# A change to a kernel

A Trainium2 kernel in Tile for eight cores. Each change is traced through the code before it is run; then its result is given, and at the end why.

## The inputs

From the reference program:

~~~python
kernel_name = 'mk_conv_preact_d1_conv_nchw8_9882b9'
_drawn_inputs = setup_float32
def setup_float32(seed: int = 0):
    np.random.seed(seed)
    _w = jnp.asarray
    def _rec_inputs():
        import jax
        import jax.numpy as jnp
        _gk = jax.random.key(0)
        x = -0.000125 + 0.9999 * jax.random.normal(jax.random.fold_in(_gk, 1), (32, 8, 256, 512), jnp.float32)
        return x
    x = _rec_inputs()
    def _L0_conv_setup():
        import jax, jax.numpy as jnp
        import numpy as np
        T, B, N, D = (32, 8, 256, 512)
        TAU = 2.0
        VTH = 1.0
        ALPHA = 4.0
        def _spike(v):
            s = jax.nn.sigmoid(ALPHA * v)
            return s + jax.lax.stop_gradient((v > 0).astype(v.dtype) - s)
        key = jax.random.key(0)
        k0, k1, k2 = jax.random.split(key, 3)
        scale = 1.0 / np.sqrt(D)
        return {'x': jax.random.normal(k0, (T, B, N, D), jnp.float32), 'tr_mx': jnp.zeros((B, N, D), jnp.float32), 'W_lif': jax.random.normal(k1, (D, D), jnp.float32) * scale, 'b_lif': jnp.zeros((D,), jnp.float32), 'W_rec': jax.random.normal(k2, (D, D), jnp.float32) * scale, 'b_rec': jnp.zeros((D,), jnp.float32)}
    _L0_conv_all = _L0_conv_setup()
    _L0_conv_in = {k: v for k, v in _L0_conv_all.items() if k in ('tr_mx', 'W_lif', 'b_lif', 'W_rec', 'b_rec', )}
    del _L0_conv_all
    return {
        "x": x,
        "L0_conv_tr_mx": _L0_conv_in["tr_mx"],
        "L0_conv_W_lif": _L0_conv_in["W_lif"],
        "L0_conv_b_lif": _L0_conv_in["b_lif"],
        "L0_conv_W_rec": _L0_conv_in["W_rec"],
        "L0_conv_b_rec": _L0_conv_in["b_rec"],
    }
def setup_float32(seed=0):
    import zlib
    import numpy as np
    out = dict(_drawn_inputs(seed))
    spreads = {'L0_conv_tr_mx': (0.0, 0.587), 'L0_conv_b_lif': (0.0, 0.1), 'L0_conv_b_rec': (0.0, 0.1)}
    factors = {}
    for name, (base, spread) in spreads.items():
        noise = np.random.default_rng([zlib.crc32(name.encode()), seed]).standard_normal(out[name].shape)
        drawn = base * np.exp(spread * noise) if base else spread * noise
        out[name] = jnp.asarray(drawn.astype(out[name].dtype))
    for name, factor in factors.items():
        out[name] = (out[name] * factor).astype(out[name].dtype)
    return out
def setup_inputs():
    return {k: jnp.asarray(v).astype(jnp.bfloat16) for k, v in setup_float32(0).items()}
~~~

## The kernel

This version passes the check below.

~~~python
import ml_dtypes
import numpy as np
from concourse import bass, mybir
from concourse.libnrt import (
    PhysicalAddress,
    get_dma_mask_from_physical,
    logical_to_physical_core_id,
)
A = mybir.AluOpType
AF = mybir.ActivationFunctionType
ET = mybir.EngineType
BF = mybir.dt.bfloat16
F32 = mybir.dt.float32
T, B, N, D = 32, 8, 256, 512
NARM = 256
RING = 5
EARLY = 12
CHUNK = 2
BATCHES = [1, 1] + [2] * 15
LOCAL = 6
POW = 2
OUTSTANDING = 2
LEAD = 7
XT = 18
def input_shard_spec():
    return {
        "x": (None, ("core_a", "core_b"), None, None),
        "L0_conv_tr_mx": (("core_a", "core_b", "hbm"), None, None),
    }
def _consts():
    c = np.zeros((128, 40), np.float32)
    c[:, 0:32] = 2.0 ** np.arange(32)[None, :]
    c[:, 32] = 1.0
    c[65, 33] = -1.0
    return c
def _constb():
    c = np.zeros((128, 384), np.float32)
    c[:, 0:128] = np.eye(128)
    c[:, [128 + 64, 128 + 65, 128 + 96]] = -1.0
    c[:, [256 + 0, 256 + 32]] = 1.0
    return c.astype(ml_dtypes.bfloat16)
def _sel():
    s = np.zeros((8, 8, 128), np.float32)
    for r in range(8):
        s[r, 2 * (r // 2) : 2 * (r // 2) + 2, :] = 1.0 / (2 * N * D)
    return s.reshape(64, 128)
def kernel(tc, ins, outs):
    nc = tc.nc
    x, out = ins["x"], outs[0]
    consts = nc.inline_tensor(_consts(), name="gn_consts")
    constb = nc.inline_tensor(_constb(), name="gn_constb")
    seld = nc.inline_tensor(_sel(), name="gn_sel")
    batch_of, starts = {}, []
    t0 = 0
    for j, n in enumerate(BATCHES):
        starts.append(t0)
        for t in range(t0, t0 + n):
            batch_of[t] = j
        t0 += n
    with (
        tc.tile_pool(name="const", bufs=1) as cp,
        tc.tile_pool(name="work", bufs=2) as wp,
        tc.tile_pool(name="pst", bufs=1, space=bass.MemoryType.PSUM) as pst,
        tc.tile_pool(name="ps1", bufs=2, space=bass.MemoryType.PSUM) as ps1,
        tc.tile_pool(name="ps2", bufs=2, space=bass.MemoryType.PSUM) as ps2,
        tc.tile_pool(name="pss", bufs=1, space=bass.MemoryType.PSUM) as pss,
    ):
        ring = [cp.tile([128, 8, 2 * D], BF, name=f"ring{i}") for i in range(RING)]
        recvs = {j: cp.tile([8, 2 * n], F32, name=f"recv{j}") for j, n in enumerate(BATCHES) if starts[j] >= LOCAL}
        xs, xo = {}, {}
        cst = cp.tile([128, 40], F32, name="cst")
        onesn = cp.tile([128, 128], F32, name="onesn")
        half = cp.tile([128, 32], F32, name="half")
        cbf = cp.tile([128, 384], BF, name="cbf")
        sel = cp.tile([8, 128], F32, name="sel")
        wlh = [cp.tile([128, 2, D], BF, name=f"wl{k}") for k in range(2)]
        wl = [wlh[k // 2][:, k % 2, :] for k in range(4)]
        ones1 = cp.tile([128, 1], BF, name="ones1")
        both0 = cp.tile([128, 2, 2 * D], BF, name="both0")
        wr = cp.tile([128, 4, D], BF, name="wr")
        bl = cp.tile([1, D], BF, name="bl")
        br = cp.tile([128, 2, D], BF, name="br")
        lst = cp.tile([128, D], BF, name="lst")
        warm = wp.tile([128, 512], BF, name="warm", tag="ja", bufs=1)
        ident = cbf[:, 0:128]
        mem = cp.tile([128, 2 * D], BF, name="mem", tag="xx", bufs=XT)
        for t in range(T):
            if t < EARLY:
                xs[t] = cp.tile([128, 2 * D], BF, name=f"x{t}", tag="xx", bufs=XT)
            else:
                xs[t] = cp.tile([128, 2 * D], BF, name=f"x{t}")
        chunks = [list(range(t, min(T, t + CHUNK))) for t in range(EARLY, T, CHUNK)]
        def load_x(t):
            src = x[t, bass.ds(own, 1)].rearrange("o (p q) d -> p (o q d)", q=2)
            nc.sync.dma_start(out=xs[t][:], in_=src)
        def load_other(t):
            src = x[t, bass.ds(1 - own, 1)].rearrange("o (p q) d -> p (o q d)", q=2)
            xo[t] = wp.tile([128, 2 * D], BF, name=f"xo{t}", tag="xo", bufs=4)
            nc.sync.dma_start(out=xo[t][:], in_=src)
        with (
            tc.collective(
                replica_groups=[list(range(8))],
                shared_outs=[r[:] for r in ring] + [r[:] for r in recvs.values()] + [xs[t][:] for t in range(EARLY, T)],
                sems=len(recvs) + 2 * RING + 2 + len(chunks),
            ) as cc,
            tc.manual_schedule(),
        ):
            sems = list(cc.sems)
            st_sems = {j: sems.pop() for j in recvs}
            arr_sems = [sems.pop() for _ in range(RING)]
            credits = [sems.pop() for _ in range(RING)]
            fed = [sems.pop() for _ in chunks]
            told = sems.pop()
            arr_half = sems.pop()
            parts = {}
            negm, rstd, rs2, R = {}, {}, {}, {}
            def part(j, o=""):
                if (j, o) not in parts:
                    parts[j, o] = cp.tile([128, 2 * BATCHES[j]], F32, name=f"part{o}{j}")
                return parts[j, o]
            def add_up(t, src, o="", on_dve=False):
                j = batch_of[t]
                i = t - starts[j]
                p = part(j, o)[:, i : i + 1]
                if on_dve:
                    jd = wp.tile([128, 2 * D], BF, name="jd", bufs=1)
                    nc.vector.tensor_scalar(jd[:], src[:], 1.0, 0.0, op0=A.mult, op1=A.add, accum_out=p)
                else:
                    ja = wp.tile([128, 2 * D], BF, name="ja", bufs=1)
                    nc.scalar.activation(ja[:], src[:], AF.Identity, accum_out=p)
            def sum_other(t):
                j = batch_of[t]
                i = t - starts[j]
                sums = pss.tile([128, 1], F32, name="sums", tag="st")
                for c in range(8):
                    nc.tensor.matmul(
                        sums[:], xo[t][:, c * 128 : (c + 1) * 128], ones1[:], start=(c == 0), stop=(c == 7)
                    )
                nc.vector.tensor_copy(part(j, "o")[:, i : i + 1], sums[:])
            def square_up(t, src, o=""):
                j = batch_of[t]
                n, i = BATCHES[j], t - starts[j]
                ja = wp.tile([128, 2 * D], BF, name="ja", bufs=1)
                nc.scalar.activation(ja[:], src[:], AF.Square, accum_out=part(j, o)[:, n + i : n + i + 1])
            def stats_send(j):
                n = BATCHES[j]
                loc = pss.tile([1, 2 * n], F32, name="loc", tag="st")
                nc.tensor.matmul(loc[:], cst[:, 32:33], part(j)[:], start=True, stop=True)
                mine = cp.tile([1, 2 * n], F32, name=f"mine{j}")
                nc.scalar.copy(mine[:], loc[:])
                inc = cc.remote_dma_broadcast_einops(
                    recvs[j][:], mine[:], remote_sem=st_sems[j], repeat="R p f -> S (R p) f"
                )
                cc.wait_inc(st_sems[j], inc, acquire=[recvs[j][:]])
            def stats_finish(j):
                n, s0 = BATCHES[j], starts[j]
                tot = pss.tile([128, 2 * n], F32, name="tot", tag="st")
                if s0 < LOCAL:
                    nc.tensor.matmul(tot[:], onesn[:], part(j)[:], start=True, stop=False)
                    nc.tensor.matmul(tot[:], onesn[:], part(j, "o")[:], start=False, stop=True)
                else:
                    nc.tensor.matmul(tot[:], sel[:], recvs[j][:], start=True, stop=True)
                ms = cp.tile([128, 2 * n], F32, name=f"ms{j}")
                m, e2 = ms[:, 0:n], ms[:, n : 2 * n]
                nm = cp.tile([128, n], F32, name=f"nm{j}")
                ve = cp.tile([128, n], F32, name=f"ve{j}")
                rd = cp.tile([128, n], F32, name=f"rd{j}")
                r2 = cp.tile([128, n], F32, name=f"r2{j}")
                sd = cp.tile([128, n], F32, name=f"sd{j}")
                rr = cp.tile([128, n], BF, name=f"rr{j}")
                for i in range(n):
                    t = s0 + i
                    negm[t] = nm[:, i : i + 1]
                    rstd[t] = rd[:, i : i + 1]
                    rs2[t] = r2[:, i : i + 1]
                    R[t] = rr[:, i : i + 1]
                nc.vector.tensor_copy(ms[:], tot[:])
                yield
                nc.vector.scalar_tensor_tensor(ve[:], m, -1.0, m, op0=A.mult, op1=A.mult)
                nc.vector.tensor_scalar(nm[:], m, -1.0, None, op0=A.mult)
                yield
                nc.vector.tensor_tensor(ve[:], ve[:], e2, op=A.add)
                nc.vector.tensor_copy(rr[64:128, :], ms[64:128, 0:n])
                yield
                nc.vector.tensor_scalar(ve[:], ve[:], 0.0, 1e-5, op0=A.max, op1=A.add)
                nc.vector.tensor_tensor(rr[96:128, :], ms[96:128, 0:n], rr[96:128, :], op=A.subtract)
                if s0 < POW:
                    nc.gpsimd.tensor_tensor(rd[:], ve[:], half[:, 0:n], op=A.pow)
                    yield
                    nc.vector.tensor_tensor(rr[0:64, :], ve[0:64, :], rd[0:64, :], op=A.mult)
                    nc.vector.tensor_tensor(sd[:], ve[:], rd[:], op=A.mult)
                    nc.vector.tensor_tensor(r2[:], rd[:], cst[:, s0 : s0 + n], op=A.mult)
                else:
                    nc.scalar.activation(sd[:], ve[:], AF.Sqrt)
                    yield
                    nc.vector.tensor_copy(rr[0:64, :], sd[0:64, :])
                    nc.vector.reciprocal(rd[:], sd[:])
                    yield
                    nc.vector.tensor_tensor(r2[:], rd[:], cst[:, s0 : s0 + n], op=A.mult)
                nc.vector.tensor_tensor(rr[32:64, :], sd[32:64, :], rr[32:64, :], op=A.subtract)
            pending = []
            def small(k=1):
                for _ in range(k):
                    while pending:
                        try:
                            next(pending[0])
                            break
                        except StopIteration:
                            pending.pop(0)
            half_a, half_b = range(2), range(2, 4)
            xT, xm, p1, g = {}, {}, {}, {}
            state = {}
            def transposed(block):
                pt = pst.tile([128, 4, 256], BF, name="pt")
                for k in range(4):
                    for q in range(2):
                        a = q * D + k * 128
                        nc.tensor.transpose(pt[:, k, q * 128 : (q + 1) * 128], block(slice(a, a + 128)), ident)
                return pt
            def first(t):
                if t == 0:
                    pt = transposed(lambda c: both0[:, bass.ds(own_pe, 1), c].rearrange("p o f -> p (o f)"))
                else:
                    pt = transposed(lambda c: xs[t][:, c])
                xT[t] = cp.tile([128, 4, 256], BF, name=f"xT{t}", tag="xx", bufs=XT)
                i = t - starts[batch_of[t]]
                total = part(batch_of[t])[:, i : i + 1]
                if t == 0:
                    nc.vector.tensor_copy(xT[t][:], pt[:])
                elif t == 1:
                    nc.vector.tensor_scalar(xT[t][:], pt[:], 1.0, 0.0, op0=A.mult, op1=A.add, accum_out=total)
                else:
                    nc.scalar.activation(xT[t][:], pt[:], AF.Identity, accum_out=total)
            def center(t):
                xm[t] = wp.tile([128, 4, 256], BF, name="xm")
                if t == 0:
                    nc.gpsimd.tensor_scalar(xm[t][:], xT[t][:], negm[t], None, op0=A.add)
                    return
                nc.scalar.activation(xm[t][:], xT[t][:], AF.Identity, bias=negm[t])
            def shifted(t):
                src = xs[t][:]
                if t == 0:
                    src = both0[:, bass.ds(own_pool, 1), :].rearrange("p o f -> p (o f)")
                nc.gpsimd.tensor_tensor(xs[t][:], src, br[:].rearrange("p q d -> p (q d)"), op=A.add)
            def product_raw(t, part=range(4)):
                if t not in p1:
                    p1[t] = ps1.tile([128, 4, 256], F32, name="p1")
                for e in part:
                    for k in range(4):
                        nc.tensor.matmul(
                            p1[t][:, e, :],
                            wl[k][:, e * 128 : (e + 1) * 128],
                            xT[t][:, k, :],
                            start=(k == 0 and e % 2 == 0),
                            stop=False,
                        )
            def product_bias(t):
                for e in range(4):
                    nc.tensor.matmul(
                        p1[t][:, e, :],
                        lst[:, e * 128 : (e + 1) * 128],
                        R[t].broadcast_to([128, 256]),
                        start=False,
                        stop=(e % 2 == 1),
                    )
            def charge(t):
                Y = wp.tile([128, 4, 256], F32, name="Y", bufs=1)
                nc.vector.scalar_tensor_tensor(Y[:], p1[t][:], rs2[t], state["u"][:], op0=A.mult, op1=A.add)
                state["Y"] = Y
            def gate(t):
                g[t] = wp.tile([128, 4, 256], BF, name="g")
                nc.vector.scalar_tensor_tensor(
                    g[t][:], state["Y"][:], float(2.0 ** (t + 1)), xm[t][:], op0=A.is_le, op1=A.mult
                )
            def reset(t):
                u = wp.tile([128, 4, 256], F32, name="u", bufs=1)
                nc.vector.scalar_tensor_tensor(
                    u[:], state["Y"][:], float(2.0 ** (t + 1)), state["Y"][:], op0=A.is_le, op1=A.mult
                )
                state["u"] = u
            p2s = {}
            def second(t, halves=range(2)):
                for q in halves:
                    p2 = ps2.tile([128, D], F32, name="p2")
                    for k in range(4):
                        nc.tensor.matmul(
                            p2[:], g[t][:, k, q * 128 : (q + 1) * 128], wr[:, k, :], start=(k == 0), stop=(k == 3)
                        )
                    p2s[t, q] = p2
            def final(t, q):
                nc.vector.scalar_tensor_tensor(
                    ring[t % RING][:, 0, q * D : (q + 1) * D],
                    p2s.pop((t, q))[:],
                    rstd[t],
                    xs[t][:, q * D : (q + 1) * D],
                    op0=A.mult,
                    op1=A.add,
                )
            def phys(lg, r, par):
                return PhysicalAddress.from_phys(logical_to_physical_core_id(lg - lg % 8 + r, par, trn_type="TRN2"))
            def engines_for(me, peers):
                masks = {i: get_dma_mask_from_physical(me.phys, peers[i].phys) for i in range(1, 8)}
                engs = {}
                for i in sorted(masks, key=lambda i: bin(masks[i]).count("1")):
                    engs[i] = next(e for e in range(16) if masks[i] >> e & 1 and e not in engs.values())
                return engs
            feeds = {c + 4: c for c in range(len(chunks))}
            def ship(t, half=None):
                s, nxt = t % RING, (t + 1) % RING
                slot = ring[s][:] if half is None else ring[s][:, :, half * D : (half + 1) * D]
                arrived = arr_half if half == 0 else arr_sems[s]
                for arm in tc.SwitchCoreId([ET.Pool], n=NARM):
                    lg, par = arm.logical, arm.node_id_4 & 1
                    r = lg % 8
                    peers = [phys(lg, i, par) for i in range(8)]
                    c = feeds.get(t)
                    if c is not None and r == 1:
                        mask = get_dma_mask_from_physical(arm.pa.phys, peers[0].phys)
                        for i in chunks[c]:
                            cc.remote_dma(
                                xs[i][:],
                                xo[i][:],
                                remote_sem=fed[c],
                                pid=peers[0].pnc,
                                routing_id=peers[0].rid,
                                dma_engine_mask=mask,
                            )
                    if c is not None and r == 0:
                        mask = get_dma_mask_from_physical(peers[1].phys, arm.pa.phys)
                        cc.wait_inc(
                            fed[c], len(chunks[c]) * bin(mask).count("1"), acquire=[xs[i][:] for i in chunks[c]]
                        )
                    if r != 0:
                        mask = get_dma_mask_from_physical(arm.pa.phys, peers[0].phys)
                        if t >= RING:
                            cc.wait_inc(credits[s], 1, block_collective=True)
                        cc.remote_dma(
                            slot[:, r, :],
                            slot[:, 0, :],
                            remote_sem=arrived,
                            pid=peers[0].pnc,
                            routing_id=peers[0].rid,
                            dma_engine_mask=mask,
                        )
                    else:
                        if half == 0:
                            cc.wait_entry_barrier(synchronizes=[ring[s][:]])
                        if RING <= t + 1 < T:
                            engs = engines_for(arm.pa, peers)
                            cc.remote_sem_update(
                                credits[nxt],
                                pid=peers[1].pnc,
                                routing_id=peers[1].rid,
                                dma_engine_mask=1 << engs[1],
                                release=[ring[nxt][:]],
                                local_sem=told,
                            )
                            cc.remote_dma_fused(
                                [
                                    bass.RemoteDMATransfer(
                                        dma_engine_mask=1 << engs[i],
                                        srcs=[],
                                        dsts=[
                                            bass.Dst(None, rid=peers[i].rid, pnc=peers[i].pnc, write_sem=credits[nxt].sem)
                                        ],
                                        alu_op=bass.HOSTGEN_ALU_COPY,
                                    )
                                    for i in range(2, 8)
                                ],
                                local_sem=told,
                            )
                        if t == T - 1:
                            cc.wait_inc(told, 7 * (T - RING), block_collective=True)
                        tot = sum(bin(get_dma_mask_from_physical(p.phys, peers[0].phys)).count("1") for p in peers[1:])
                        cc.wait_inc(arrived, tot, acquire=[slot])
            pieces = []
            def store(t, half=None):
                slot = ring[t % RING][:]
                dst = out[t].rearrange("b (p q) d -> p b (q d)", q=2)
                with tc.If(pid == 0):
                    for i in range(2 if half is None else 1):
                        if half is None:
                            part = (slice(None), slice(4 * i, 4 * i + 4), slice(None))
                        else:
                            part = (slice(None), slice(None), slice(half * D, half * D + D))
                        if len(pieces) >= OUTSTANDING:
                            nc.sync.keepalive_nop([nc.sync.lower_ap(pieces[-OUTSTANDING])])
                        nc.sync.dma_start(out=dst[part], in_=slot[part])
                        pieces.append(dst[part])
            wld = ins["L0_conv_W_lif"][:, :].rearrange("(h k p) e -> h p k e", p=128, k=2)
            nc.scalar.dma_start(out=cbf[:], in_=constb[:, :])
            for i in range(2):
                nc.sync.dma_start(out=both0[:, i, :], in_=x[0, i].rearrange("(p q) d -> p (q d)", q=2))
            for k in range(2):
                nc.scalar.dma_start(out=wlh[k][:], in_=wld[k])
            nc.sync.dma_start(out=mem[:], in_=ins["L0_conv_tr_mx"][0].rearrange("(p q) d -> p (q d)", q=2))
            nc.gpsimd.dma_start(out=cst[:], in_=consts[:, :])
            nc.gpsimd.dma_start(out=bl[:], in_=ins["L0_conv_b_lif"][:].rearrange("(o d) -> o d", o=1))
            pid = nc.sync.partition_id()
            own = pid % 2
            own_pe = nc.tensor.partition_id() % 2
            own_pool = nc.gpsimd.partition_id() % 2
            nc.vector.memset(warm[:], 0.0)
            nc.vector.memset(onesn[:], 1.0 / (2 * N * D))
            nc.vector.memset(half[:], -0.5)
            nc.vector.memset(ones1[:], 1.0)
            wact = cp.tile([128, 8], F32, name="wact")
            nc.vector.memset(wact[:], 0.0)
            nc.scalar.activation(wact[:], wact[:], AF.Sqrt)
            load_x(1)
            load_other(1)
            nc.sync.dma_start(out=wr[:], in_=ins["L0_conv_W_rec"][:, :].rearrange("(k p) e -> p k e", p=128))
            nc.sync.dma_start(
                out=br[:],
                in_=ins["L0_conv_b_rec"][:].rearrange("(o q d) -> o q d", o=1, q=1).broadcast_to([128, 2, D]),
            )
            load_x(2)
            load_other(2)
            load_x(3)
            load_other(3)
            nc.sync.dma_start(out=sel[:], in_=seld[bass.ds(pid * 8, 8), :])
            load_x(4)
            load_other(4)
            for t in range(5, EARLY):
                load_x(t)
            wps = ps2.tile([128, D], F32, name="p2")
            for i in range(5):
                nc.tensor.matmul(wps[:], warm[:, 0:128], warm[:], start=True, stop=True)
            add_up(0, both0[:, 0, :], "", True)
            square_up(0, both0[:, 0, :])
            add_up(0, both0[:, 1, :], "o", True)
            first(0)
            square_up(0, both0[:, 1, :], "o")
            rows = ps2.tile([128, D], F32, name="p2")
            nc.tensor.matmul(rows[:], cbf[0:1, 256:384], bl[:], start=True, stop=False)
            fin = stats_finish(0)
            for k in range(4):
                nc.tensor.matmul(rows[:], cbf[:, 128:256], wl[k], start=False, stop=(k == 3))
                if k == 1:
                    for _ in range(4):
                        next(fin)
            rowh = wp.tile([128, D], BF, name="rowh", tag="jd", bufs=1)
            nc.scalar.copy(rowh[:], rows[:])
            nc.vector.scalar_tensor_tensor(lst[:], rowh[:], cst[:, 33:34], rows[:], op0=A.mult, op1=A.add)
            for _ in fin:
                pass
            center(0)
            product_raw(0, half_a)
            memt = transposed(lambda c: mem[:, c])
            u0 = wp.tile([128, 4, 256], F32, name="u", bufs=1)
            nc.scalar.activation(u0[:], memt[:], AF.Copy)
            state["u"] = u0
            product_raw(0, half_b)
            product_bias(0)
            square_up(1, xs[1])
            square_up(1, xo[1], "o")
            def paced(t):
                if t < 3 or t - 3 >= len(chunks):
                    return
                c = chunks[t - 3]
                nc.sync.keepalive_nop([nc.sync.lower_ap(xm[t][:])])
                with tc.If(pid != 0):
                    for i in c:
                        load_x(i)
                for i in c:
                    xo[i] = wp.tile([128, 2 * D], BF, name=f"xo{i}", tag="xo", bufs=4)
                with tc.If(pid == 1):
                    for i in c:
                        nc.sync.dma_start(out=xo[i][:], in_=x[i, 0].rearrange("(p q) d -> p (q d)", q=2))
            def ship_out(t, half=None):
                ship(t, half)
                store(t, half)
            def finish(t):
                pending.append(stats_finish(batch_of[t]))
                small()
            def square_own(*ts):
                for t in ts:
                    if t < T:
                        square_up(t, xs[t])
            def square_other(t):
                square_up(t, xo[t], "o")
            def take(*ts):
                for t in ts:
                    if t < T:
                        first(t)
            def tell(t):
                if t < T and t >= LOCAL and (t == T - 1 or batch_of[t + 1] != batch_of[t]):
                    stats_send(batch_of[t])
            add_up(1, xo[1], "o", True)
            charge(0)
            first(1)
            gate(0)
            finish(1)
            shifted(0)
            product_raw(1, half_a)
            second(0, [0])
            small(3)
            square_up(2, xs[2])
            square_up(2, xo[2], "o")
            reset(0)
            center(1)
            final(0, 0)
            ship_out(0, 0)
            small(9)
            product_raw(1, half_b)
            product_bias(1)
            take(2)
            second(0, [1])
            sum_other(2)
            shifted(1)
            square_own(3)
            square_other(3)
            charge(1)
            gate(1)
            final(0, 1)
            ship_out(0, 1)
            take(3)
            product_raw(2, half_a)
            sum_other(3)
            finish(2)
            second(1, [0])
            small(3)
            shifted(2)
            square_own(4)
            center(2)
            take(4)
            product_raw(2, half_b)
            reset(1)
            small(9)
            product_bias(2)
            final(1, 0)
            second(1, [1])
            square_other(4)
            load_other(5)
            charge(2)
            final(1, 1)
            ship_out(1)
            sum_other(4)
            product_raw(3)
            product_bias(3)
            shifted(3)
            square_own(5)
            take(5)
            square_other(5)
            gate(2)
            sum_other(5)
            second(2)
            reset(2)
            center(3)
            final(2, 0)
            finish(4)
            shifted(4)
            take(6)
            square_own(6)
            charge(3)
            small(1)
            final(2, 1)
            ship_out(2)
            paced(3)
            product_raw(4)
            take(7)
            gate(3)
            small(2)
            square_own(7)
            center(4)
            second(3, [0])
            tell(7)
            reset(3)
            small(9)
            product_bias(4)
            second(3, [1])
            final(3, 0)
            shifted(5)
            take(8)
            square_own(8)
            charge(4)
            final(3, 1)
            ship_out(3)
            paced(4)
            product_raw(5)
            product_bias(5)
            take(9)
            square_own(9)
            gate(4)
            second(4)
            tell(9)
            center(5)
            reset(4)
            final(4, 0)
            shifted(6)
            take(10)
            square_own(10)
            charge(5)
            final(4, 1)
            ship_out(4)
            paced(5)
            finish(6)
            product_raw(6)
            take(11)
            small(2)
            gate(5)
            small()
            second(5)
            center(6)
            square_own(11)
            reset(5)
            take(12)
            square_own(12)
            tell(11)
            small(9)
            product_bias(6)
            final(5, 0)
            shifted(7)
            for t in range(6, T):
                if t + 2 < T and starts[batch_of[t + 2]] == t + 2:
                    pending.append(stats_finish(batch_of[t + 2]))
                    steps = (1, 1, 2)
                else:
                    steps = (1, 9, 0)
                charge(t)
                small(steps[0])
                final(t - 1, 1)
                small(steps[1])
                ship_out(t - 1)
                paced(t)
                if t + 1 < T:
                    product_raw(t + 1)
                    product_bias(t + 1)
                if t + 2 < T:
                    shifted(t + 2)
                take(t + LEAD)
                square_own(t + LEAD)
                gate(t)
                second(t)
                if t + 1 < T:
                    center(t + 1)
                tell(t + LEAD)
                small(steps[2])
                reset(t)
                final(t, 0)
            final(T - 1, 1)
            ship_out(T - 1)
~~~

## The check

Each version is built for the chip and then run in the instruction-level simulator with its race detector on. The run must end, and the outputs must be finite and agree with the reference within bounds. A version can fail by a data race, a semaphore race, a deadlock, NaN or inf, wrong values, a read of memory that it has not written, or a refusal by the build. The simulator fills memory that was never written with NaN and refuses most reads of bytes that still belong to an earlier tile. Tile gives a tile its slot at its first write; tiles of one tag take their slots in the order in which the code first writes them, while other ready work may be reordered; a deadlock over slots is found when the kernel is built.

## Change 1, to the kernel above

~~~diff
--- before.py
+++ after.py
@@ -128,15 +128,19 @@
                 else:
                     ja = wp.tile([128, 2 * D], BF, name="ja", bufs=1)
                     nc.scalar.activation(ja[:], src[:], AF.Identity, accum_out=p)
-            def sum_other(t):
-                j = batch_of[t]
-                i = t - starts[j]
-                sums = pss.tile([128, 1], F32, name="sums", tag="st")
-                for c in range(8):
+            def sum_both(j):
+                n = BATCHES[j]
+                sums = pss.tile([128, n], F32, name="sums", tag="st")
+                todo = [(i, src[starts[j] + i], c) for i in range(n) for src in (xs, xo) for c in range(8)]
+                for k, (i, src, c) in enumerate(todo):
                     nc.tensor.matmul(
-                        sums[:], xo[t][:, c * 128 : (c + 1) * 128], ones1[:], start=(c == 0), stop=(c == 7)
+                        sums[:, i : i + 1],
+                        src[:, c * 128 : (c + 1) * 128],
+                        ones1[:],
+                        start=(k == 0),
+                        stop=(k == len(todo) - 1),
                     )
-                nc.vector.tensor_copy(part(j, "o")[:, i : i + 1], sums[:])
+                nc.vector.tensor_copy(part(j)[:, 0:n], sums[:])
             def square_up(t, src, o=""):
                 j = batch_of[t]
                 n, i = BATCHES[j], t - starts[j]
@@ -228,7 +232,9 @@
                 if t == 0:
                     nc.vector.tensor_copy(xT[t][:], pt[:])
                 elif t == 1:
-                    nc.vector.tensor_scalar(xT[t][:], pt[:], 1.0, 0.0, op0=A.mult, op1=A.add, accum_out=total)
+                    nc.vector.tensor_copy(xT[t][:], pt[:])
+                elif t < LOCAL:
+                    nc.scalar.activation(xT[t][:], pt[:], AF.Copy)
                 else:
                     nc.scalar.activation(xT[t][:], pt[:], AF.Identity, accum_out=total)
             def center(t):
@@ -242,11 +248,11 @@
                 if t == 0:
                     src = both0[:, bass.ds(own_pool, 1), :].rearrange("p o f -> p (o f)")
                 nc.gpsimd.tensor_tensor(xs[t][:], src, br[:].rearrange("p q d -> p (q d)"), op=A.add)
-            def product_raw(t, part=range(4)):
+            def product_raw(t, part=range(4), ks=range(4)):
                 if t not in p1:
                     p1[t] = ps1.tile([128, 4, 256], F32, name="p1")
                 for e in part:
-                    for k in range(4):
+                    for k in ks:
                         nc.tensor.matmul(
                             p1[t][:, e, :],
                             wl[k][:, e * 128 : (e + 1) * 128],
@@ -391,9 +397,9 @@
             nc.scalar.dma_start(out=cbf[:], in_=constb[:, :])
             for i in range(2):
                 nc.sync.dma_start(out=both0[:, i, :], in_=x[0, i].rearrange("(p q) d -> p (q d)", q=2))
-            for k in range(2):
-                nc.scalar.dma_start(out=wlh[k][:], in_=wld[k])
-            nc.sync.dma_start(out=mem[:], in_=ins["L0_conv_tr_mx"][0].rearrange("(p q) d -> p (q d)", q=2))
+            nc.scalar.dma_start(out=wlh[0][:], in_=wld[0])
+            nc.sync.dma_start(out=wlh[1][:], in_=wld[1])
+            nc.scalar.dma_start(out=mem[:], in_=ins["L0_conv_tr_mx"][0].rearrange("(p q) d -> p (q d)", q=2))
             nc.gpsimd.dma_start(out=cst[:], in_=consts[:, :])
             nc.gpsimd.dma_start(out=bl[:], in_=ins["L0_conv_b_lif"][:].rearrange("(o d) -> o d", o=1))
             pid = nc.sync.partition_id()
@@ -404,6 +410,8 @@
             nc.vector.memset(onesn[:], 1.0 / (2 * N * D))
             nc.vector.memset(half[:], -0.5)
             nc.vector.memset(ones1[:], 1.0)
+            for j in range(1, len(BATCHES) - len(recvs)):
+                nc.vector.memset(part(j, "o")[:, 0 : BATCHES[j]], 0.0)
             wact = cp.tile([128, 8], F32, name="wact")
             nc.vector.memset(wact[:], 0.0)
             nc.scalar.activation(wact[:], wact[:], AF.Sqrt)
@@ -424,35 +432,39 @@
             for t in range(5, EARLY):
                 load_x(t)
             wps = ps2.tile([128, D], F32, name="p2")
-            for i in range(5):
-                nc.tensor.matmul(wps[:], warm[:, 0:128], warm[:], start=True, stop=True)
+            def busy(n):
+                for _ in range(n):
+                    nc.tensor.matmul(wps[:], warm[:, 0:128], warm[:], start=True, stop=True)
+            busy(6)
             add_up(0, both0[:, 0, :], "", True)
             square_up(0, both0[:, 0, :])
             add_up(0, both0[:, 1, :], "o", True)
             first(0)
             square_up(0, both0[:, 1, :], "o")
+            busy(4)
             rows = ps2.tile([128, D], F32, name="p2")
             nc.tensor.matmul(rows[:], cbf[0:1, 256:384], bl[:], start=True, stop=False)
             fin = stats_finish(0)
-            for k in range(4):
+            for k in range(2):
+                nc.tensor.matmul(rows[:], cbf[:, 128:256], wl[k], start=False, stop=False)
+            product_raw(0, ks=(0, 1))
+            for _ in range(4):
+                next(fin)
+            for k in range(2, 4):
                 nc.tensor.matmul(rows[:], cbf[:, 128:256], wl[k], start=False, stop=(k == 3))
-                if k == 1:
-                    for _ in range(4):
-                        next(fin)
             rowh = wp.tile([128, D], BF, name="rowh", tag="jd", bufs=1)
             nc.scalar.copy(rowh[:], rows[:])
             nc.vector.scalar_tensor_tensor(lst[:], rowh[:], cst[:, 33:34], rows[:], op0=A.mult, op1=A.add)
             for _ in fin:
                 pass
             center(0)
-            product_raw(0, half_a)
+            square_up(1, xs[1])
             memt = transposed(lambda c: mem[:, c])
             u0 = wp.tile([128, 4, 256], F32, name="u", bufs=1)
             nc.scalar.activation(u0[:], memt[:], AF.Copy)
             state["u"] = u0
-            product_raw(0, half_b)
+            product_raw(0, ks=(2, 3))
             product_bias(0)
-            square_up(1, xs[1])
             square_up(1, xo[1], "o")
             def paced(t):
                 if t < 3 or t - 3 >= len(chunks):
@@ -486,12 +498,14 @@
             def tell(t):
                 if t < T and t >= LOCAL and (t == T - 1 or batch_of[t + 1] != batch_of[t]):
                     stats_send(batch_of[t])
-            add_up(1, xo[1], "o", True)
             charge(0)
             first(1)
+            sum_both(1)
             gate(0)
+            busy(3)
             finish(1)
             shifted(0)
+            take(2)
             product_raw(1, half_a)
             second(0, [0])
             small(3)
@@ -499,43 +513,39 @@
             square_up(2, xo[2], "o")
             reset(0)
             center(1)
+            small(9)
             final(0, 0)
             ship_out(0, 0)
-            small(9)
             product_raw(1, half_b)
             product_bias(1)
-            take(2)
             second(0, [1])
-            sum_other(2)
             shifted(1)
             square_own(3)
             square_other(3)
             charge(1)
-            gate(1)
+            take(3)
             final(0, 1)
             ship_out(0, 1)
-            take(3)
-            product_raw(2, half_a)
-            sum_other(3)
+            sum_both(2)
             finish(2)
+            gate(1)
+            product_raw(2)
             second(1, [0])
             small(3)
             shifted(2)
             square_own(4)
             center(2)
-            take(4)
-            product_raw(2, half_b)
             reset(1)
             small(9)
             product_bias(2)
+            second(1, [1])
+            take(4)
             final(1, 0)
-            second(1, [1])
             square_other(4)
             load_other(5)
             charge(2)
             final(1, 1)
             ship_out(1)
-            sum_other(4)
             product_raw(3)
             product_bias(3)
             shifted(3)
@@ -543,8 +553,8 @@
             take(5)
             square_other(5)
             gate(2)
-            sum_other(5)
             second(2)
+            sum_both(3)
             reset(2)
             center(3)
             final(2, 0)
~~~

### Trace

1. The hunks, in order.
 - `sum_other` becomes `sum_both(j)`: one PSUM tile `sums` of [128, n], tag `st`; it sums `xs` and `xo` and copies to `part(j)[:, 0:n]`.
 - `first`: t = 1 uses a plain copy, t = 2 to 5 use `AF.Copy`, with no accumulator.
 - `product_raw` gains `ks`.
 - Weight and `mem` loads change queues.
 - Memsets of `part(j, "o")[:, 0:n]` are added.
 - The warm-up loop becomes `busy(n)`, called with 6, 4 and 3; it reads `warm` (tag `ja`) and writes `wps` (tag `p2`).
 - `rows`, `fin` and `product_raw(0, ...)` are interleaved anew; `square_up(1, xs[1])` moves earlier.
 - In the hand schedule, `take`, `gate`, `second`, `small` and the sums are moved.

2. `sum_both`: do sources and columns exist when read? BATCHES starts 1, 1, 2, 2, so batch 1 is t = 1, batch 2 is t = 2, 3 and batch 3 is t = 4, 5. `xs[1..5]` and `xo[1..5]` are all loaded before their sums (`load_other(5)` precedes `sum_both(3)`). `shifted(t)` overwrites `xs[t]` with bias added: `shifted(1)` follows `sum_both(1)`, `shifted(2)` follows `sum_both(2)`, and `shifted(4)` follows `sum_both(3)`. Every sum sees raw data.

3. Does the second column accumulate properly with one start? For n = 2 there are 32 matmuls into one bank. k = 0 starts, column 0 takes 16, and column 1 begins at k = 16 without start. The Trainium skill's PSUM page says a first matmul clears the bits of the whole 2 KiB bank and that a later one overwrites where a bit is clear. Column 1's bit is clear, so its first matmul overwrites. Correct.

4. Totals. `stats_finish` for starts below 6 adds `part(j)` and `part(j, "o")`. The first now holds own plus other in its sum columns. The second must be zero there: `len(BATCHES) - len(recvs)` is 17 - 13 = 4, so the memsets cover j = 1, 2, 3. Square columns still come from `square_up` with both names. Batch 0 keeps `add_up` for both. `first` drops its accumulator for exactly t = 1 to 5, so nothing overwrites the sums. t = 6 and later keep it.

5. `product_raw(0, ks=(0, 1))` followed by `ks=(2, 3)`: a p1 tile is 4 KiB, two banks, with e = 0, 1 in the first. Start comes at e = 0, k = 0 and e = 2, k = 0. e = 1 overwrites on clear bits; the second call never has k = 0, so it only adds. The tile is made once, because of `if t not in p1`. Closed.

6. Tag `xx`, 18 slots. First writes: `mem`, x1 to x11 (12 so far), xT0, xT1, x0 from `shifted(0)`, xT2, xT3, xT4: 18. xT5 takes the slot freed when the `mem` transposes end; xT6 can take x1's, whose last reader `final(1, 1)` precedes `take(6)`. `take(2)` still comes after `shifted(0)`, so the order of first writes is kept.

7. Tag `p2`, two slots: `wps` and `rows`. The third tile is written in `second(0, [0])`. `wps` is now last written by `busy(3)`, which the code puts before `second(0, [0])` on the same engine. The slot is free in time.

8. Tag `ja`, one slot. The tile is made by `warm = wp.tile([128, 512], BF, name="warm", tag="ja", bufs=1)` and takes the slot at `nc.vector.memset(warm[:], 0.0)`. The next tile of this tag is `ja` in `square_up`, also `bufs=1`, first written by `square_up(0, both0[:, 0, :])`. Before the change, all five readers of `warm` stood ahead of that call. When is `warm` finished now? `busy` reads `warm[:, 0:128]` and `warm[:]` at three places: `busy(6)` before the first square, `busy(4)` after `first(0)`, and `busy(3)` after `gate(0)`.

9. `busy(4)` alone: TensorE reaches it after the `first(0)` transposes, which need `both0`, `cbf` and `pt` but nothing that ScalarE computes. The first square would merely wait. No cycle from this one.

10. `busy(3)`: on TensorE it stands behind the `stats_finish(0)` matmul `nc.tensor.matmul(tot[:], onesn[:], part(j)[:], start=True, stop=False)`, which reads all of `part(0)`, square column included. That column is written only by `square_up(0, both0[:, 0, :])`, through the same activation that writes `ja`. So the square waits for the `ja` slot, the slot waits for `busy(3)`, `busy(3)` waits in TensorE order for the `tot` matmul, and that matmul waits for the square. The cycle is closed with the numbers 1 slot, 2 tiles.

11. Can anything break that cycle? By data alone `busy(3)` depends only on `warm` and `wps`, so a scheduler free to hoist it ahead of the `tot` matmul would let it go. The block is under `tc.manual_schedule()`, and the hand-placed `small` and `busy` calls only make sense if each engine keeps the written order. What that call permits is not printed, which leaves some doubt. Under the written order there is no way out, and the diff does not touch the `warm` line.

12. Remaining places. Tag `xo`, four slots: xo5 reuses xo1's, read last by `sum_both(1)` and the earlier square, both ahead of `load_other(5)`. xo12 and xo13 follow the sums of xo2 and xo3. `gate(1)` after `sum_both(2)` still precedes `second(1, [0])` and `reset(1)`; the single `Y` is rewritten by `charge(2)` only later. `final(0, 0)` after `small(9)` needs `rstd[0]` and `xs[0]`, both ready. p1 for t = 2 reuses the slot read by `charge(0)`. Tag `st`: `sums` is copied out before `tot` is written, in both engines' order. `AF.Copy` already serves `u0` from PSUM.

13. Weighing: the arithmetic, sums and PSUM flags hold. The fault met first is the single `ja` slot, kept by `warm` until a matmul that itself waits on the first `ja` writer. It does not depend on timing, and it should appear as a slot deadlock while the kernel is built, before any value is computed.

Verdict before the run: it deadlocks (chance of passing: 12 in 100).

### Result

The version deadlocked.

~~~text
concourse.bass_interp.DeadlockException: Deadlock detected!
Tile ja_241 (needed by I-242, InstActivation from kernel.py::148) is waiting for a slot of tag 'ja' (without tag= or offset=, a tile's tag is its name) of pool 'work' (bufs=1); all of that tag's slots are held by warm_143.
If the tiles on a line above must be live at the same time, raise bufs= for their tag or give some of them another tag.
Core 0, ins I-258, InstActivation from kernel.py::148 deadlocked waiting for instruction I-242, InstActivation from kernel.py::148 to start in instruction I-258
Core 0, ins I-277, InstMatmult from kernel.py::163 deadlocked waiting for instruction I-242, InstActivation from kernel.py::148 to complete in instruction I-277
Core 0, ins I-278, InstMatmult from kernel.py::164 deadlocked waiting for instruction I-258, InstActivation from kernel.py::148 to complete in instruction I-278
Core 0, ins I-278, InstMatmult from kernel.py::164 deadlocked waiting for instruction I-277, InstMatmult from kernel.py::163 to start in instruction I-278
Core 0, ins I-286, InstTensorCopy from kernel.py::181 deadlocked waiting for instruction I-278, InstMatmult from kernel.py::164 to complete in instruction I-286
Core 0, ins I-287, InstTensorScalarPtr from kernel.py::183 deadlocked waiting for instruction I-286, InstTensorCopy from kernel.py::181 to complete in instruction I-287
Core 0, ins I-288, InstTensorScalarPtr from kernel.py::184 deadlocked waiting for instruction I-286, InstTensorCopy from kernel.py::181 to complete in instruction I-288
Core 0, ins I-288, InstTensorScalarPtr from kernel.py::184 deadlocked waiting for instruction I-287, InstTensorScalarPtr from kernel.py::183 to start in instruction I-288
Core 0, ins I-289, InstTensorTensor from kernel.py::186 deadlocked waiting for instruction I-286, InstTensorCopy from kernel.py::181 to complete in instruction I-289
Core 0, ins I-289, InstTensorTensor from kernel.py::186 deadlocked waiting f
~~~

## Trying a fix

Step 10 found this: warm_143 holds the one `ja` slot that ja_241 needs for the first square, I-242; the `tot` matmuls I-277 and I-278 wait behind that square, with `busy(3)` after them. `warm` needs a slot whose next claimant follows `busy(3)`: two-slot tag `g` supplies it.

~~~diff
--- before.py
+++ after.py
@@ -82,5 +82,5 @@
         br = cp.tile([128, 2, D], BF, name="br")
         lst = cp.tile([128, D], BF, name="lst")
-        warm = wp.tile([128, 512], BF, name="warm", tag="ja", bufs=1)
+        warm = wp.tile([128, 512], BF, name="warm", tag="g")
         ident = cbf[:, 0:128]
         mem = cp.tile([128, 2 * D], BF, name="mem", tag="xx", bufs=XT)
~~~

The first square now finds `ja` empty. `warm` and `g[0]` take the two `g` slots; `g[1]` waits for `busy(3)`, which needs nothing from `gate(1)`. No bytes are added, which matters because the printed tiles come to roughly 207 KiB per partition. Remaining risk: the moved sums and gates behind the first fault, whose `st`, `xx`, `p2` and `xo` orders appear free of cycles. Chance of passing: 87 in 100.

The patched version passed the check.

The run confirms that giving `warm` the tag `g` removes the deadlock over `ja`; the patched version was not run on a chip. It cures the fault and keeps all of change 1, with the full width of `warm`. It gives up no overlap: `gate(1)` already stood on VectorE behind the copy of batch 1's `tot`, which TensorE computes after `busy(3)`. The hunks that moved work passed together, so none is proven alone.

## Why change 1 failed

The deciding rule comes from the check's slot rule and from the message: a tile waits at its first write until a slot of its tag is free, and a slot is freed only after the last use of its tile. The earlier kernel had the same `warm` line, protected because all five reads stood before the first square.

On a chip. The build stops while the instructions are being ordered, so no program exists and nothing reaches a chip.

The trace in hindsight. The verdict before the run was right. Steps 8 and 10 decided it and hold.

Of the counts, these hold: 32 matmuls with column 1 starting at k = 16, 17 - 13 = 4, and 18 first writes in tag `xx`.

Step 11 rested on unprinted behaviour of `tc.manual_schedule()`; the result bears out that `busy(3)` was not hoisted ahead of `tot`. Step 9's finding that `busy(4)` alone makes no cycle was not run by itself. The trace named no second fault, and the patched version, which passed, keeps the sums, memsets and `product_raw` order that it cleared.

To carry over. When a change adds later uses of a tile that shares its tag with others, find the tile that will need its slot, and check whether the new last use waits, by its engine's order or by data, for that tile's first write. With one slot it is the next tile of the tag.
